# A change to a kernel

A Trainium2 kernel in raw Bass. Each change is traced through the code before it is run; then its result is given, and at the end why.

## The inputs

From the reference program:

~~~python
kernel_name = 'mk_pixart_resid_d1_seqx_r4_b9a11b'
~~~

The reference program's inputs, by name, type and shape:

~~~text
x: float32 [16, 256, 256]
ctx_1024: float32 [16, 120, 256]
condB_pt: float32 [16]
_lenS2: int32 [16]
L0_xcond_W_a: float32 [256, 256]
L0_xcond_W_c: float32 [256, 512]
L0_ffn_w12: float32 [8, 1024, 256]
L0_ffn_w3: float32 [8, 256, 512]
L0_ffn_gate_w: float32 [8, 256]
~~~

## The kernel

This version passes the check below. Parts that the changes do not touch are left out, as marked.

~~~python
import concourse.bass as bass
from concourse import mybir
from contextlib import ExitStack
F32 = mybir.dt.float32
F32R = mybir.dt.float32r
BF16 = mybir.dt.bfloat16
I32 = mybir.dt.int32
ACT = mybir.ActivationFunctionType
ALU = mybir.AluOpType
AX = mybir.AxisListType
ds = bass.ds
P = 128
NB = 16
QT = 2
D = 256
DC = D // P
L = 120
NE = 8
FH = 512
FC = FH // P
TOK = NB * QT * P
WINDOW, DEV_POW, MASKED, EPS = 16.0, 128.0, 1.0e9, 1.0e-5
META = D
IDCOL = META + NE
ROW = 272
CAP = TOK + P
XS_ROWS = NE * CAP + P
NBLK = 2 * TOK // P + NE - 1
TABW = 3
RT = 2 * QT
WE = DC * 2 * FH + FC * D
PC = 1024
EARLY = 6
LATE = NE - EARLY
WCH = 2 * PC
CHUNKS = EARLY * WE // WCH
LATEP = LATE * WE // PC
POOLP = 4
WALL = 2 * NE * WE
LATE0 = 2 * EARLY * WE
W2OFF = 2 * DC * 2 * FH
BIG = 3.0e38
CREDIT = 4
U = 4
PEEL = 8
def done(n):
    return CREDIT + 1 + n
def freed(n, ring):
    return CREDIT + 1 + n - ring
def landed(n, u):
    return (n - u) * (16 // U) + 16
def settle(engine, sem):
    engine.sem_inc(sem, 1)
def link(engine, instruction, sem, value):
    instruction.then_inc(sem, 1)
    engine.wait_ge(sem, value)
def build(nc, x_d, ctx_d, cond_d, len_d, wa_d, wc_d, w_d, gate_d, out_d):
    xs = nc.dram_tensor("expert_rows", [XS_ROWS, ROW], F32, kind="Internal").ap()
    x_v = x_d.rearrange("(b j p) d -> p b j d", j=QT, p=P)
    out_v = out_d[0:TOK, :].rearrange("(b j p) d -> p b j d", j=QT, p=P)
    with ExitStack() as ctx:
        def sem(name):
            return ctx.enter_context(nc.semaphore(name))
        def place(stack):
            return lambda name, shape, dt=F32: stack.enter_context(nc.sbuf_tensor(name, shape, dt))
        sb = place(ctx)
        ident = sb("ident", [P, P])
        tail = sb("tail", [P, ROW])
        tab = sb("tab", [1, NBLK, TABW], I32)
        tailrow = sb("tailrow", [1, NE], I32)
        with ExitStack() as two:
            sb = place(two)
            wall = sb("wall", [P, WALL], F32R)
            xb = sb("xb", [P, U, ROW])
            meta = sb("meta", [P, U, NE + 1])
            xt2 = sb("xt2", [P, 2, 2, DC, P], F32R)
            sil = sb("sil", [P, FH])
# ... lines 78 to 80 left out
        late = wall[:, LATE0:WALL].rearrange("p (q h c) -> p q h c", h=2, c=PC)
        late_raw = late[:, :, 1, :].bitcast(F32)
        with ExitStack() as one:
            sb = place(one)
            sb("early_parts", [P, LATE0])
            room = nc.sbuf_base + 2 * LATE * WE * 4
            xt = sb("x", [P, U, QT, D])
            h = sb("h", [P, 2, QT, D])
            hT = sb("hT", [P, 2, QT, DC, P])
            th = sb("th", [P, QT, D])
            wst = sb("wst", [P, WCH])
            cx = sb("cx", [P, U, DC, L])
            wa = sb("wa", [P, DC, D])
# ... lines 94 to 107 left out
            lidx = sb("lidx", [P, L])
            keep = sb("keep", [P, L])
            bias = sb("bias", [P, L])
            assert nc.sbuf_base <= room
        with ExitStack() as one:
            sb = place(one)
            sb("all_parts", [P, WALL])
            h2T = sb("h2T", [P, QT, DC, P])
            xrow = sb("xrow", [P, U * QT, ROW])
# ... lines 117 to 127 left out
            mv = sb("mv", [P, U, 4, 2])
            ve = sb("ve", [P, 4])
            rstd = sb("rstd", [P, U, 4])
            nmr = sb("nmr", [P, QT])
            mhalf = sb("mhalf", [P, 4])
            sc = sb("sc", [P, RT, NE])
            m12 = sb("m12", [P, 2, RT])
# ... lines 135 to 160 left out
        def bank(name, shape, stack):
            return stack.enter_context(nc.psum_tensor(name, shape, F32))
# ... lines 163 to 181 left out
        s_mat = sem("s_mat")
        s_x = [sem(f"s_xin{i}") for i in range(U)]
        s_cx = [sem(f"s_cx{i}") for i in range(U)]
        s_w = sem("s_w")
        s_res = [sem(f"s_res{i}") for i in range(U)]
        s_fill = sem("s_fill")
        s_scat = sem("s_scat")
        s_rows = sem("s_rows")
        s_late = sem("s_late")
        s_xb = [sem(f"s_xb{i}") for i in range(U)]
        s_add = sem("s_add")
        s_settle_pool = sem("s_settle_pool")
# ... lines 194 to 201 left out
        s_ve = sem("s_ve")
        s_rstd = sem("s_rstd")
        s_h = sem("s_h")
        s_hTp = sem("s_hTp")
        s_hT = sem("s_hT")
# ... lines 207 to 209 left out
        s_kn = sem("s_kn")
        s_vg = sem("s_vg")
        s_s = sem("s_s")
        s_t = sem("s_t")
        s_ex = sem("s_ex")
        s_ri = sem("s_ri")
        s_en = sem("s_en")
        s_eTp = sem("s_eTp")
        s_eT = sem("s_eT")
        s_o = sem("s_o")
        s_th = sem("s_th")
        s_x2 = sem("s_x2")
        s_nmr = sem("s_nmr")
        s_h2 = sem("s_h2")
        s_h2Tp = sem("s_h2Tp")
        s_h2T = sem("s_h2T")
        s_g = sem("s_g")
        s_sc = sem("s_sc")
        s_dm = sem("s_dm")
        s_e2 = sem("s_e2")
        s_occ = sem("s_occ")
        s_p = sem("s_p")
        s_pe = sem("s_pe")
        s_idx = sem("s_idx")
        s_acc = sem("s_acc")
        s_r = sem("s_r")
        s_q = sem("s_q")
        s_whi = sem("s_whi")
        s_wlo = sem("s_wlo")
# ... lines 239 to 241 left out
        s_tab = sem("s_tab")
        s_late_hi = sem("s_late_hi")
        s_late_lo = sem("s_late_lo")
        s_xtp = sem("s_xtp")
        s_meta = sem("s_meta")
        s_xhi = sem("s_xhi")
        s_xlo = sem("s_xlo")
        s_h1 = sem("s_h1")
        s_hh = sem("s_hh")
        s_sil = sem("s_sil")
        s_hid = sem("s_hid")
        s_htp = sem("s_htp")
        s_hhi = sem("s_hhi")
        s_hlo = sem("s_hlo")
        s_y = sem("s_y")
        s_yb = sem("s_yb")
        R_OPS, Q_OPS = 11, 6
        block = ctx.enter_context(nc.Block())
        def start(engine, *sems):
            for s in sems:
                engine.sem_inc(s, CREDIT)
        STEPS1 = NB + 6
        def here(n):
            return not isinstance(n, int) or 0 <= n < NB
        def pair(s, u):
            return u % 2 == 1 and here(s - 5)
        def numbered(s, u):
            return u % 2 == 0 and here(s - 6)
        def chunk(s, u):
            return u % 2 == 0 and (not isinstance(s, int) or s < 2 * CHUNKS)
        def phase1(engine, step):
            for s in range(PEEL):
                step(s, s % U)
            with engine.Fori(PEEL, NB - U + 1, U) as g:
                for u in range(U):
                    step(g + u, u)
            for s in range(NB, STEPS1):
                step(s, s % U)
        STEPS2 = NBLK + 2
        def exists(n):
            return not isinstance(n, int) or 0 <= n < NBLK
        def phase2(engine, step, peel):
            end = peel + (NBLK - peel) // U * U
            for i in range(peel):
                step(i, i % U)
            with engine.Fori(peel, end - U + 1, U) as g:
                for u in range(U):
                    step(g + u, (peel + u) % U)
            for i in range(end, STEPS2):
                step(i, i % U)
        def entry(b, column):
            return tab[0:1, ds(b, 1), column:column + 1].rearrange("a b c -> a (b c)")
        @block.sync
        def _(sp):
            sp.dma_start(cond[:, :], cond_d.rearrange("(a n) -> a n", a=1).to_broadcast([P, NB])).then_inc(s_pos, 16)
            sp.dma_start(leni[:, :], len_d.rearrange("(a n) -> a n", a=1).to_broadcast([P, NB])).then_inc(s_pos, 16)
            def load(b, u):
                if not isinstance(b, int) or b >= U:
                    sp.wait_ge(s_res[u], 4 * (b - u))
                    sp.wait_ge(s_h2, freed(b, U))
                    sp.wait_ge(s_v, freed(b, U))
                sp.dma_start(xt[:, u, :, :], x_v[:, ds(b, 1), :, :].rearrange("p b j d -> p (b j) d")).then_inc(s_x[u], 16)
                sp.dma_start(cx[:, u, :, :], ctx_d[:, ds(b, 1), :, :].rearrange("p b c l -> p (b c) l")).then_inc(s_cx[u], 16)
            def load_chunk(s):
                if not isinstance(s, int) or s >= 2:
                    sp.wait_ge(s_wlo, done(s - 1))
                sp.dma_start(wst[:, :], w_d[:, ds(s * PC, WCH)]).then_inc(s_w, 16)
            def store(b, u):
                sp.wait_ge(s_x2, done(b))
                sp.dma_start(out_v[:, ds(b, 1), :, :].rearrange("p b j d -> p (b j) d"), xt[:, u, :, :]).then_inc(s_res[u], 16)
            load(0, 0)
            sp.dma_start(wc[:, :, :], wc_d).then_inc(s_mat, 16)
            sp.dma_start(wa[:, :, :], wa_d).then_inc(s_mat, 16)
            load_chunk(0)
            sp.dma_start(gw[:, :, :], gate_d).then_inc(s_mat, 16)
            for b in range(1, U):
                load(b, b)
                if b % 2 == 0:
                    load_chunk(b)
            with sp.Fori(U, NB - U + 1, U) as g:
                for u in range(U):
                    if u % 2 == 0:
                        load_chunk(g + u)
                    store(g + (u - U), u)
                    load(g + u, u)
            load_chunk(NB)
            for b in range(NB - U, NB):
                store(b, b % U)
            for u in range(U):
                sp.wait_ge(s_res[u], 16 * (NB // U))
            sp.wait_ge(s_h2, done(NB - 1))
            sp.wait_ge(s_wlo, done(2 * CHUNKS - 1))
            sp.dma_start(late_raw, w_d[:, EARLY * WE:NE * WE].rearrange("p (q c) -> p q c", c=PC)).then_inc(s_late, 16)
            sp.dma_start(xs[NE * CAP:NE * CAP + P, :], tail[:, :]).then_inc(s_fill, 16)
            sp.dma_start(out_d[TOK:TOK + P, :], tail[:, 0:D]).then_inc(s_fill, 16)
            sp.wait_ge(s_tailrow, 1)
            for e in range(NE):
                r = sp.value_load(tailrow[0:1, e:e + 1], min_val=e * CAP, max_val=e * CAP + TOK)
                sp.dma_start(xs[ds(r, P), :], tail[:, :]).then_inc(s_fill, 16)
            sp.wait_ge(s_tab, 1)
            sp.wait_ge(s_scat, 64 * NB)
            sp.wait_ge(s_fill, 16 * (NE + 2))
            def load_block(b, u):
                r = sp.value_load(entry(b, 0), min_val=0, max_val=NE * CAP)
                sp.wait_ge(s_xtp, freed(b, U))
                sp.wait_ge(s_meta, freed(b, U))
                sp.dma_start(xb[:, u, :], xs[ds(r, P), :]).then_inc(s_xb[u], 16)
            for b in range(U):
                load_block(b, b)
# ... lines 351 to 357 left out
        def _(pool):
            start(pool, s_x2, s_rstd, s_rows)
            n = 0
            def made(instruction):
                nonlocal n
                n += 1
                link(pool, instruction, s_iota, n)
# ... lines 365 to 372 left out
            def rest():
                made(pool.memset(ones[:, :], 1.0))
                pool.affine_select(out=tri[:, :], in_=ones[:, :], compare_op=ALU.is_gt, fill=0.0,
                                   base=0, pattern=[[1, P]], channel_multiplier=-1)
                pool.iota(tokid[:, :], pattern=[[P, NB * QT]], base=0, channel_multiplier=1)
                pool.iota(ecap[:, :], pattern=[[CAP, NE]], base=0, channel_multiplier=0, **exact)
                pool.iota(rank8[:, :], pattern=[[-1, NE]], base=NE, channel_multiplier=0, **exact)
                pool.iota(j128[:, :], pattern=[[P, TOK // P]], base=0, channel_multiplier=0, **exact)
                pool.iota(biota[:, :], pattern=[[1, NBLK]], base=0, channel_multiplier=0, **exact)
                pool.memset(one8[:, :], 1.0)
                pool.memset(acc[:, :], 0.0)
                pool.memset(xrow[:, :, META:ROW], 0.0)
                made(pool.memset(tail[:, :], 0.0))
                pool.iota(tail[:, IDCOL:IDCOL + 1].bitcast(I32), pattern=[[0, 1]], base=TOK,
                          channel_multiplier=1).then_inc(s_cst, 1)
            def step(s, u):
                o, uo = s - 2, (u - 2) % U
                h_ = s - 3
                c, uc = s - 6, (u - 6) % U
                def scatter(k, j):
                    tile = uc % 2 * QT + j
                    pool.indirect_dma_start(
                        xs, bass.IndirectOffsetOnAxis(ap=idx[:, uc // 2, k, tile:tile + 1], axis=0),
                        xrow[:, uc * QT + j, :], None).then_inc(s_scat, 16)
                lo, hi = (0 if here(s) else 2), (4 if here(h_) else 2)
                if lo < hi:
                    pool.wait_ge(s_ve, done(s))
                    pool.tensor_tensor(rstd[:, u, lo:hi], ve[:, lo:hi], mhalf[:, lo:hi], ALU.pow).then_inc(s_rstd, 1)
                if isinstance(s, int) and s == 0:
                    rest()
                if here(c):
                    if not isinstance(c, int) or c > 0:
                        pool.wait_ge(s_scat, 64 * c)
                    pool.sem_inc(s_rows, 1)
                    pool.wait_ge(s_idx, done(c))
                    settle(pool, s_settle_pool)
                    scatter(0, 0)
                    scatter(1, 0)
                if here(o):
                    pool.wait_ge(s_th, done(o))
                    pool.tensor_tensor(xt[:, uo, :, :], xt[:, uo, :, :], th[:, :, :], ALU.add).then_inc(s_x2, 1)
                if here(c):
                    scatter(0, 1)
                    scatter(1, 1)
            phase1(pool, step)
            for q in range(POOLP, LATEP):
                pool.wait_ge(s_late_hi, q + 1)
                pool.tensor_tensor(late[:, q, 1, :], late_raw[:, q, :], late[:, q, 0, :].bitcast(F32),
                                   ALU.subtract).then_inc(s_late_lo, 1)
            def step2(i, u):
                k, uk = i - 2, (u - 2) % U
                if exists(k):
                    pool.wait_ge(s_yb, done(k))
                    if not isinstance(k, int) or k > 0:
                        pool.wait_ge(s_add, 16 * k)
                    settle(pool, s_settle_pool)
                    pool.indirect_dma_start(out_d, bass.IndirectOffsetOnAxis(ap=meta[:, uk, NE:NE + 1].bitcast(I32), axis=0),
                                            yb[:, uk % 2, :], None, compute_op=ALU.add).then_inc(s_add, 16)
            pool.wait_ge(s_fill, 16 * (NE + 2))
            for u in range(U):
                pool.wait_ge(s_res[u], 16 * (NB // U))
            phase2(pool, step2, 3)
        @block.scalar
        def _(act):
            start(act, s_vg, s_eT, s_hT, s_h2T, s_e2, s_whi, s_th, s_ex, s_h2, s_xhi, s_hhi, s_sil, s_yb)
            act.wait_ge(s_gdev, 2)
            act.activation(gauss[:, :], gdev[:, :], ACT.Exp, scale=-1.0 / DEV_POW).then_inc(s_gauss, 1)
            act.wait_ge(s_gauss, 1)
            def step(s, u):
                a, ua = s - 1, (u - 1) % U
                o, uo = s - 2, (u - 2) % U
                h_, uh = s - 3, (u - 3) % U
                if here(a):
                    act.wait_ge(s_hTp, done(a))
                    act.wait_ge(s_o, freed(a, 2))
                    act.activation(hT[:, ua % 2, :, :, :], psHT[:, :, :, :], ACT.Copy).then_inc(s_hT, 1)
                if here(o):
                    act.wait_ge(s_eTp, done(o))
                    act.wait_ge(s_o, freed(o, 1))
                    act.activation(eT[:, :, :], psSE[0:L, 2:4, :], ACT.Copy).then_inc(s_eT, 1)
                if chunk(s, u):
                    act.wait_ge(s_w, 8 * s + 16)
                    act.activation(wall[:, ds(s * 2 * PC, 2 * WCH)].rearrange("p (q h c) -> p q h c", h=2, c=PC)[:, :, 0, :],
                                   wst[:, :].rearrange("p (q c) -> p q c", c=PC), ACT.Copy).then_inc(s_whi, 2)
                if here(a):
                    act.wait_ge(s_t, done(a))
                    act.wait_ge(s_en, freed(a, 1))
                    for j in range(QT):
                        e = act.activation(ex[:, j, :], tS[:, j, :], ACT.Exp, bias=tmin[:, j:j + 1], scale=-1.0,
                                           accum_out=rsum[:, j:j + 1])
                    e.then_inc(s_ex, 1)
                if here(h_):
                    act.wait_ge(s_nmr, done(h_))
                    act.wait_ge(s_rows, freed(h_, U - 1))
                    for j in range(QT):
                        norm = act.activation(xrow[:, uh * QT + j, 0:D], xt[:, uh, j, :], ACT.Identity,
                                              bias=nmr[:, j:j + 1], scale=rstd[:, u, 2 + j:3 + j])
                    norm.then_inc(s_h2, 1)
                if here(o):
                    act.wait_ge(s_o, done(o))
                    act.wait_ge(s_x2, freed(o, 1))
                    act.activation(th[:, :, :], psO[:, :, :], ACT.Tanh).then_inc(s_th, 1)
                if pair(s, u):
                    act.wait_ge(s_dm, done(s - 4))
                    act.activation(e2[:, :], dm[:, :], ACT.Exp).then_inc(s_e2, 2)
                if here(s):
                    act.wait_ge(s_v, done(s))
                    act.wait_ge(s_o, freed(s, 2))
                    act.activation(vg[:, u % 2, :], psV[0:L, 0:D], ACT.Copy,
                                   scale=gauss[:, ds(s, 1)]).then_inc(s_vg, 1)
                if here(h_):
                    act.wait_ge(s_h2Tp, done(h_))
                    act.wait_ge(s_g, freed(h_, 1))
                    act.activation(h2T[:, :, :, :], psH2T[:, :, :, :], ACT.Copy).then_inc(s_h2T, 1)
            phase1(act, step)
            act.wait_ge(s_late, 16)
            for q in range(LATEP):
                act.activation(late[:, q, 0, :], late_raw[:, q, :], ACT.Copy).then_inc(s_late_hi, 1)
            def step2(i, u):
                j, k, uk = i - 1, i - 2, (u - 2) % U
                if exists(i):
                    act.wait_ge(s_xtp, done(i))
                    act.wait_ge(s_hh, freed(i, 2))
                    act.activation(xt2[:, u % 2, 0, :, :], psX[:, 0:DC, :], ACT.Copy).then_inc(s_xhi, 1)
                if exists(k):
                    act.wait_ge(s_htp, done(k))
                    act.wait_ge(s_y, freed(k, 1))
                    act.activation(ht2[:, 0, :, :], psHH[:, :, :], ACT.Copy).then_inc(s_hhi, 1)
                if exists(j):
                    act.wait_ge(s_h1, done(j))
                    act.wait_ge(s_hid, freed(j, 1))
                    act.activation(sil[:, :], psH1[:, :], ACT.Silu).then_inc(s_sil, 1)
                if exists(k):
                    e = act.value_load(entry(k, 1), min_val=0, max_val=NE - 1)
                    act.wait_ge(s_y, done(k))
                    if not isinstance(k, int) or k > 1:
                        act.wait_ge(s_add, 16 * (k - 1))
                    act.activation(yb[:, uk % 2, :], psY[:, uk % 2, 0:D], ACT.Copy,
                                   scale=meta[:, uk, ds(e, 1)]).then_inc(s_yb, 1)
            phase2(act, step2, 4)
        @block.vector
        def _(dve):
            start(dve, s_kn, s_ve, s_h, s_t, s_en, s_nmr, s_occ, s_pe, s_idx, s_acc, s_sc, s_dm, s_wlo,
                  s_meta, s_xlo, s_hid, s_hlo)
            dve.wait_ge(s_pos, 32)
            dve.wait_ge(s_cst, 2)
# ... lines 519 to 522 left out
            link(dve, dve.tensor_scalar(gdev[:, :], cond[0:L, :], pcol[0:L, 0:1], None, ALU.subtract), s_gdev, 1)
            dve.tensor_tensor(gdev[:, :], gdev[:, :], gdev[:, :], ALU.mult).then_inc(s_gdev, 1)
            d8 = rank8[:, :].unsqueeze(1).to_broadcast([P, RT, NE])
            def wide(v):
                return v.unsqueeze(2).to_broadcast([P, RT, NE])
            def step(s, u):
# ... lines 529 to 531 left out
                def r_after(n):
                    dve.wait_ge(s_r, R_OPS * (s - 5) + 2 * n)
                def q_after(n, r0):
                    dve.wait_ge(s_q, Q_OPS * r0 + 2 * n)
                if here(h_):
                    dve.wait_ge(s_x2, done(h_))
                    dve.bn_stats(bst[:, 2, :], xt[:, uh, 0, :]).then_inc(s_st2, 1)
                if here(h_):
                    dve.bn_stats(bst[:, 3, :], xt[:, uh, 1, :]).then_inc(s_st2, 1)
                if here(s):
                    dve.wait_ge(s_x[u], landed(s, u))
                    dve.bn_stats(bst[:, 0, :], xt[:, u, 0, :]).then_inc(s_st1, 1)
                    dve.bn_stats(bst[:, 1, :], xt[:, u, 1, :]).then_inc(s_st1, 1)
                if here(h_):
# ... lines 546 to 571 left out
                if lo < hi:
                    if here(h_):
                        dve.wait_ge(s_st2, 4 * h_ + 4)
                    if here(s):
                        dve.wait_ge(s_st1, 4 * s + 4)
                    dve.wait_ge(s_rstd, done(s - 1))
                    dve.tensor_scalar(ve[:, lo:hi], mv[:, u, lo:hi, 1:2].rearrange("p a b -> p (a b)"),
                                      EPS, None, ALU.add).then_inc(s_ve, 1)
                if route:
                    r_after(1)
                    dve.tensor_tensor(rt[:, :, :], sc[:, :, :], wide(m12[:, 0, :]), ALU.is_equal).then_inc(s_r, 2)
                if here(s):
                    dve.tensor_scalar(keep[:, :], lidx[:, :], first[:, ds(s, 1)], -1.0,
                                      ALU.is_ge, ALU.mult).then_inc(s_ms, 1)
                if route:
                    r_after(2)
                    dve.tensor_tensor(rk[:, :, :], rt[:, :, :], d8, ALU.mult).then_inc(s_r, 2)
                if numbered(s, u):
                    q_after(6, s - 6)
                    dve.wait_ge(s_rows, done(s - 8))
                    with nc.allow_low_precision(reason="sums of whole numbers below 2**24 are exact"):
                        dve.tensor_reduce(idx[:, (u - 6) % U // 2, :, :], q8[:, :, :, :], AX.X, ALU.add).then_inc(s_idx, 2)
                    q_after(5, s - 6)
                    dve.tensor_tensor(acc[:, :], acc[:, :], occs[:, :], ALU.add).then_inc(s_acc, 2)
                if here(s):
                    dve.wait_ge(s_ms, 3 * s + 1)
                    dve.scalar_tensor_tensor(out=keep[:, :], in0=lidx[:, :], scalar=last[:, ds(s, 1)], in1=keep[:, :],
                                             op0=ALU.is_le, op1=ALU.mult).then_inc(s_ms, 1)
                if route:
                    r_after(3)
                    dve.tensor_reduce(k12[:, 0, :], rk[:, :, :], AX.X, ALU.max).then_inc(s_r, 2)
                if here(h_):
                    dve.wait_ge(s_rstd, done(s))
                    dve.wait_ge(s_h2, freed(h_, 1))
                    dve.scalar_tensor_tensor(out=nmr[:, :], in0=mv[:, u, 2:4, 0:1].rearrange("p a b -> p (a b)"),
                                             scalar=-1.0, in1=rstd[:, u, 2:4], op0=ALU.mult, op1=ALU.mult).then_inc(s_nmr, 1)
                if route:
                    r_after(4)
                    dve.tensor_tensor(oh[:, 0, :, :], d8, wide(k12[:, 0, :]), ALU.is_equal).then_inc(s_r, 2)
                if here(a):
# ... lines 612 to 614 left out
                    for j in range(QT):
                        t = dve.tensor_tensor_reduce(out=tS[:, j, :], in0=psSE[:, j, 0:L], in1=bias[:, :],
                                                     scale=1.0, scalar=BIG, op0=ALU.add, op1=ALU.min,
                                                     accum_out=tmin[:, j:j + 1])
                    t.then_inc(s_t, 1)
                if route:
                    r_after(5)
                    dve.scalar_tensor_tensor(out=rt[:, :, :], in0=oh[:, 0, :, :], scalar=-BIG, in1=sc[:, :, :],
                                             op0=ALU.mult, op1=ALU.add).then_inc(s_r, 2)
                if here(s):
                    dve.wait_ge(s_rstd, done(s))
                    dve.wait_ge(s_hTp, freed(s, 2))
                    dve.tensor_scalar(h[:, u % 2, 0, :], xt[:, u, 0, :], mv[:, u, 0, 0:1], rstd[:, u, 0:1],
                                      ALU.subtract, ALU.mult)
                if route:
                    r_after(6)
                    dve.tensor_reduce(m12[:, 1, :], rt[:, :, :], AX.X, ALU.max).then_inc(s_r, 2)
                if here(s):
                    dve.tensor_scalar(h[:, u % 2, 1, :], xt[:, u, 1, :], mv[:, u, 1, 0:1], rstd[:, u, 1:2],
                                      ALU.subtract, ALU.mult).then_inc(s_h, 1)
                if route:
                    r_after(7)
                    dve.wait_ge(s_e2, done(s - 6))
                    dve.tensor_tensor(dm[:, :], m12[:, 1, :], m12[:, 0, :], ALU.subtract).then_inc(s_dm, 2)
                    dve.tensor_tensor(rk[:, :, :], rt[:, :, :], wide(m12[:, 1, :]), ALU.is_equal).then_inc(s_r, 2)
                if here(a):
                    dve.wait_ge(s_ex, done(a))
                    dve.reciprocal(rinv[:, :], rsum[:, :]).then_inc(s_ri, 1)
                if route:
                    r_after(8)
                    dve.tensor_tensor(rt[:, :, :], rk[:, :, :], d8, ALU.mult).then_inc(s_r, 2)
                if here(a):
                    dve.wait_ge(s_ri, a + 1)
                    dve.wait_ge(s_eTp, freed(a, 1))
                    dve.tensor_tensor(en[:, :, :], ex[:, :, :], rinv[:, :].unsqueeze(2).to_broadcast([P, QT, L]),
                                      ALU.mult).then_inc(s_en, 1)
                if route:
                    r_after(9)
                    dve.tensor_reduce(k12[:, 1, :], rt[:, :, :], AX.X, ALU.max).then_inc(s_r, 2)
                if here(s):
                    dve.wait_ge(s_ms, 3 * s + 2)
                    dve.wait_ge(s_k, done(s))
                    dve.wait_ge(s_s, freed(s, 1))
                    dve.tensor_tensor(kn[:, :, :], psK[:, :, 0:L],
                                      keep[:, :].unsqueeze(1).to_broadcast([P, DC, L]), ALU.mult).then_inc(s_kn, 1)
                if route:
                    r_after(10)
                    dve.tensor_tensor(oh[:, 1, :, :], d8, wide(k12[:, 1, :]), ALU.is_equal).then_inc(s_r, 2)
                if here(s):
                    dve.tensor_scalar(bias[:, :], keep[:, :], MASKED, MASKED, ALU.mult, ALU.add).then_inc(s_ms, 1)
                if chunk(s, u):
                    dve.wait_ge(s_whi, done(s + 1))
                    parts = wall[:, ds(s * 2 * PC, 2 * WCH)].rearrange("p (q h c) -> p q h c", h=2, c=PC)
                    dve.tensor_tensor(parts[:, :, 1, :], wst[:, :].rearrange("p (q c) -> p q c", c=PC),
                                      parts[:, :, 0, :].bitcast(F32), ALU.subtract).then_inc(s_wlo, 2)
                if route:
                    r_after(11)
                    dve.tensor_tensor(occ[:, :, :], oh[:, 0, :, :], oh[:, 1, :, :], ALU.add).then_inc(s_occ, 2)
                    dve.wait_ge(s_e2, done(s - 4))
                    dve.tensor_scalar(den[:, :], e2[:, :], 1.0, None, ALU.add).then_inc(s_q, 2)
                    dve.tensor_tensor(rt[:, :, :], oh[:, 1, :, :], wide(e2[:, :]), ALU.mult).then_inc(s_q, 2)
                    q_after(1, s - 5)
                    dve.reciprocal(p1[:, :], den[:, :]).then_inc(s_q, 2)
                    q_after(2, s - 5)
                    dve.tensor_tensor(rk[:, :, :], rt[:, :, :], oh[:, 0, :, :], ALU.add).then_inc(s_q, 2)
                    dve.wait_ge(s_occ, done(s - 4))
                    dve.tensor_reduce(occs[:, :], occ[:, :, :].rearrange("p j e -> p e j"), AX.X, ALU.add).then_inc(s_q, 2)
                    dve.tensor_copy(xrow[:, (u - 5) % U * QT:(u - 5) % U * QT + RT, IDCOL:IDCOL + 1].bitcast(I32),
# ... lines 683 to 688 left out
            def t(instruction):
                nonlocal q
                q += 1
                link(dve, instruction, s_tc, q)
# ... lines 693 to 695 left out
            NJ = TOK // P
# ... lines 697 to 707 left out
            def column(c):
                return tab[:, :, c:c + 1].rearrange("a b c -> a (b c)")
# ... lines 710 to 712 left out
            dve.tensor_copy(column(1), eb[:, :])
            dve.tensor_scalar(column(2), eb[:, :], float(2 * WE), None, ALU.mult)
            dve.tensor_scalar(column(0), rowb[:, :], float(NE * CAP), None, ALU.min).then_inc(s_tab, 1)
            for q in range(POOLP):
                dve.wait_ge(s_late_hi, q + 1)
                dve.tensor_tensor(late[:, q, 1, :], late_raw[:, q, :], late[:, q, 0, :].bitcast(F32),
                                  ALU.subtract).then_inc(s_late_lo, 1)
            def step2(i, u):
                j, k = i - 1, i - 2
                if exists(i):
                    dve.wait_ge(s_xb[u], landed(i, u))
                    if not isinstance(i, int) or i >= U:
                        dve.wait_ge(s_add, 16 * (i - U + 1))
                    dve.tensor_copy(meta[:, u, :], xb[:, u, META:IDCOL + 1]).then_inc(s_meta, 1)
                    dve.wait_ge(s_xhi, done(i))
                    dve.tensor_tensor(xt2[:, u % 2, 1, :, :], psX[:, 0:DC, :], xt2[:, u % 2, 0, :, :].bitcast(F32),
                                      ALU.subtract).then_inc(s_xlo, 1)
                if exists(k):
                    dve.wait_ge(s_hhi, done(k))
                    dve.tensor_tensor(ht2[:, 1, :, :], psHH[:, :, :], ht2[:, 0, :, :].bitcast(F32),
                                      ALU.subtract).then_inc(s_hlo, 1)
                if exists(j):
                    dve.wait_ge(s_sil, done(j))
                    dve.wait_ge(s_hh, done(j))
                    dve.wait_ge(s_htp, freed(j, 1))
                    dve.tensor_tensor(hid[:, :], sil[:, :], psH2[:, :], ALU.mult).then_inc(s_hid, 1)
            phase2(dve, step2, 4)
        @block.tensor
        def _(pe):
            start(pe, s_k, s_v, s_eTp, s_hTp, s_h2Tp, s_o, s_p, s_s, s_g, s_xtp, s_htp, s_h1, s_hh, s_y)
            pe.wait_ge(s_mat, 48)
            pe.wait_ge(s_cst, 3)
            pe.wait_ge(s_gauss, 1)
            def step(s, u):
# ... lines 747 to 750 left out
                def old_rows(j):
                    for c in range(DC):
                        pe.matmul(psO[:, j, :], hT[:, uo % 2, j, c, :], wc[:, DC + c, :], start=c == 0, stop=False)
# ... lines 754 to 801 left out
                if here(s):
                    pe.wait_ge(s_cx[u], landed(s, u))
                    pe.wait_ge(s_kn, freed(s, 1))
                    for m in range(DC):
                        for c in range(DC):
                            mm = pe.matmul(psK[:, m, 0:L], wa[:, c, m * P:(m + 1) * P], cx[:, u, c, :],
                                           start=c == 0, stop=c == DC - 1)
                    mm.then_inc(s_k, 1)
                    pe.wait_ge(s_vg, freed(s, 1))
                    for c in range(DC):
                        mm = pe.matmul(psV[0:L, 0:D], cx[:, u, c, :], wc[:, c, :], start=c == 0, stop=c == DC - 1)
                    mm.then_inc(s_v, 1)
                if here(h_):
                    pe.wait_ge(s_h2, done(h_))
                    pe.wait_ge(s_h2T, freed(h_, 1))
                    for j in range(QT):
                        for c in range(DC):
                            mm = pe.transpose(psH2T[:, j, c, :], xrow[:, uh * QT + j, c * P:(c + 1) * P], ident[:, :])
                    mm.then_inc(s_h2Tp, 1)
            phase1(pe, step)
            pe.wait_ge(s_acc, done(NB - 1))
            pe.matmul(total, ones[:, :], acc[:, :], start=True, stop=True).then_inc(s_tot, 1)
            pe.wait_ge(s_tab, 1)
            at_w12, at_w3, at_next = (pe.alloc_register(n) for n in ("at_w12", "at_w3", "at_next"))
            pe.reg_mov(at_w12, 0)
            pe.reg_mov(at_w3, 0)
            pe.reg_mov(at_next, 0)
            pe.wait_ge(s_late_lo, LATEP)
            def step2(i, u):
                j, uj = i - 1, (u - 1) % U
                k, uk = i - 2, (u - 2) % U
                limit = dict(min_val=0, max_val=2 * (NE - 1) * WE)
                if exists(i):
                    pe.wait_ge(s_xb[u], landed(i, u))
                    pe.wait_ge(s_xlo, freed(i, 1))
                    for c in range(DC):
                        mm = pe.transpose(psX[:, c, :], xb[:, u, c * P:(c + 1) * P], ident[:, :])
                    mm.then_inc(s_xtp, 1)
                if exists(k):
                    pe.wait_ge(s_hid, done(k))
                    pe.wait_ge(s_hlo, freed(k, 1))
                    for c in range(FC):
                        mm = pe.transpose(psHH[:, c, :], hid[:, c * P:(c + 1) * P], ident[:, :])
                    mm.then_inc(s_htp, 1)
                if exists(j):
                    w = pe.snap(at_w12, **limit)
                    pe.wait_ge(s_xlo, done(j))
                    for half, (dst, free, out) in enumerate(((psH1, s_sil, s_h1), (psH2, s_hid, s_hh))):
                        pe.wait_ge(free, freed(j, 1))
                        n = 0
                        for xpart, wpart in ((0, 0), (0, 1), (1, 0)):
                            for c in range(DC):
                                mm = pe.matmul(dst[:, :], xt2[:, uj % 2, xpart, c, :],
                                               wall[:, ds(w + ((2 * c + wpart) * PC + half * FH), FH)],
                                               start=n == 0, stop=n == 3 * DC - 1)
                                n += 1
                        mm.then_inc(out, 1)
                if exists(i):
                    pe.reg_load(at_next, entry(i, 2))
                if exists(k):
                    w = pe.snap(at_w3, **limit)
                    pe.wait_ge(s_yb, freed(k, 2))
                    pe.wait_ge(s_hhi, done(k))
                    n = 0
                    for hpart, wpart in ((0, 0), (0, 1), (1, 0)):
                        if hpart == 1:
                            pe.wait_ge(s_hlo, done(k))
                        for c in range(FC):
                            mm = pe.matmul(psY[:, uk % 2, 0:D], ht2[:, hpart, c, :],
                                           wall[:, ds(w + (W2OFF + wpart * PC + c * D), D)],
                                           start=n == 0, stop=n == 3 * FC - 1)
                            n += 1
                    mm.then_inc(s_y, 1)
                pe.reg_mov(at_w3, at_w12)
                pe.reg_mov(at_w12, at_next)
            phase2(pe, step2, 2)
def kernel(x, ctx_1024, condB_pt, _lenS2, L0_xcond_W_a, L0_xcond_W_c, L0_ffn_w12, L0_ffn_w3, L0_ffn_gate_w):
# ... lines 879 to 881 left out
    def chunks(a):
        return a.reshape(-1, P, a.shape[-1]).transpose(1, 0, 2)
    x, cx, wa, wc = (np.asarray(v) for v in (x, ctx_1024, L0_xcond_W_a, L0_xcond_W_c))
# ... lines 885 to 899 left out
    args = [nc.dram_tensor(k, v.shape, mybir.dt.from_np(v.dtype), kind="ExternalInput").ap() for k, v in arrays.items()]
    out = nc.dram_tensor("out_rows", (TOK + P, D), F32, kind="ExternalOutput").ap()
# ... lines 902 to 905 left out
~~~

## The check

Each version is built for the chip and then run in the instruction-level simulator with its race detector on. The run must end, and the outputs must be finite and agree with the reference within bounds. A version can fail by a data race, a semaphore race, a deadlock, NaN or inf, wrong values, a read of memory that it has not written, or a refusal by the build. The simulator fills memory that was never written with NaN and refuses most reads of bytes that still belong to an earlier tile. The race detector takes semaphore waits and drains, with what follows from them, as order. Queue order serves between TensorE's matmuls and transposes, except in the row-tile case below; on another engine it does not order a compute instruction's write after an earlier compute instruction's read, whatever the distance. It also counts as data races, when nothing orders them, two engines on one PSUM bank and 32-partition quadrant, reads included; two matmuls from different row tiles of one tiling mode into one bank and quadrant; and two Pool instructions in which different Q7 cores both read or both write the same 16 partitions, the cores being counted from each operand's start partition. A wait on an engine's compute instruction covers its earlier compute instructions. Most reads of SBUF or PSUM bytes last written under another tensor's name are refused, padding included.

## Change 1, to the kernel above

~~~diff
--- before.py
+++ after.py
@@ -35,7 +35,7 @@
 WCH = 2 * PC
 CHUNKS = EARLY * WE // WCH
 LATEP = LATE * WE // PC
-POOLP = 4
+POOLP = 2
 WALL = 2 * NE * WE
 LATE0 = 2 * EARLY * WE
 W2OFF = 2 * DC * 2 * FH
@@ -83,8 +83,7 @@
         with ExitStack() as one:
             sb = place(one)
             sb("early_parts", [P, LATE0])
-            room = nc.sbuf_base + 2 * LATE * WE * 4
-            xt = sb("x", [P, U, QT, D])
+            last_piece = nc.sbuf_base + (2 * LATE * WE - 2 * PC) * 4
             h = sb("h", [P, 2, QT, D])
             hT = sb("hT", [P, 2, QT, DC, P])
             th = sb("th", [P, QT, D])
@@ -108,7 +107,12 @@
             lidx = sb("lidx", [P, L])
             keep = sb("keep", [P, L])
             bias = sb("bias", [P, L])
-            assert nc.sbuf_base <= room
+            assert nc.sbuf_base <= last_piece
+        with ExitStack() as one:
+            sb = place(one)
+            sb("before_x", [P, WALL - 2 * PC])
+            xt = sb("x", [P, U, QT, D])
+            assert U * QT * D <= 2 * PC
         with ExitStack() as one:
             sb = place(one)
             sb("all_parts", [P, WALL])
@@ -128,7 +132,7 @@
             mv = sb("mv", [P, U, 4, 2])
             ve = sb("ve", [P, 4])
             rstd = sb("rstd", [P, U, 4])
-            nmr = sb("nmr", [P, QT])
+            nmr = sb("nmr", [P, 2, 4])
             mhalf = sb("mhalf", [P, 4])
             sc = sb("sc", [P, RT, NE])
             m12 = sb("m12", [P, 2, RT])
@@ -187,7 +191,7 @@
         s_fill = sem("s_fill")
         s_scat = sem("s_scat")
         s_rows = sem("s_rows")
-        s_late = sem("s_late")
+        s_late = [sem(f"s_late{i}") for i in range(LATEP)]
         s_xb = [sem(f"s_xb{i}") for i in range(U)]
         s_add = sem("s_add")
         s_settle_pool = sem("s_settle_pool")
@@ -242,6 +246,7 @@
         s_tab = sem("s_tab")
         s_late_hi = sem("s_late_hi")
         s_late_lo = sem("s_late_lo")
+        s_pool_lo = sem("s_pool_lo")
         s_xtp = sem("s_xtp")
         s_meta = sem("s_meta")
         s_xhi = sem("s_xhi")
@@ -268,7 +273,9 @@
         def numbered(s, u):
             return u % 2 == 0 and here(s - 6)
         def chunk(s, u):
-            return u % 2 == 0 and (not isinstance(s, int) or s < 2 * CHUNKS)
+            if not isinstance(s, int):
+                return s // 2 + 1 if u % 2 == 0 else None
+            return {0: 0, 2: 1, 3: 2}.get(s, s // 2 + 1 if s % 2 == 0 and s < NB else None)
         def phase1(engine, step):
             for s in range(PEEL):
                 step(s, s % U)
@@ -302,36 +309,46 @@
                     sp.wait_ge(s_v, freed(b, U))
                 sp.dma_start(xt[:, u, :, :], x_v[:, ds(b, 1), :, :].rearrange("p b j d -> p (b j) d")).then_inc(s_x[u], 16)
                 sp.dma_start(cx[:, u, :, :], ctx_d[:, ds(b, 1), :, :].rearrange("p b c l -> p (b c) l")).then_inc(s_cx[u], 16)
-            def load_chunk(s):
-                if not isinstance(s, int) or s >= 2:
-                    sp.wait_ge(s_wlo, done(s - 1))
-                sp.dma_start(wst[:, :], w_d[:, ds(s * PC, WCH)]).then_inc(s_w, 16)
+            def load_half(n, half):
+                if half == 0 and (not isinstance(n, int) or n > 0):
+                    sp.wait_ge(s_wlo, freed(n, 1))
+                sp.dma_start(wst[:, half * PC:(half + 1) * PC], w_d[:, ds(n * WCH + half * PC, PC)]).then_inc(s_w, 16)
             def store(b, u):
                 sp.wait_ge(s_x2, done(b))
                 sp.dma_start(out_v[:, ds(b, 1), :, :].rearrange("p b j d -> p (b j) d"), xt[:, u, :, :]).then_inc(s_res[u], 16)
             load(0, 0)
+            sp.dma_start(wa[:, :, :], wa_d).then_inc(s_mat, 16)
             sp.dma_start(wc[:, :, :], wc_d).then_inc(s_mat, 16)
-            sp.dma_start(wa[:, :, :], wa_d).then_inc(s_mat, 16)
-            load_chunk(0)
+            load(1, 1)
+            load_half(0, 0)
+            load_half(0, 1)
             sp.dma_start(gw[:, :, :], gate_d).then_inc(s_mat, 16)
-            for b in range(1, U):
-                load(b, b)
-                if b % 2 == 0:
-                    load_chunk(b)
+            load(2, 2)
+            load_half(1, 0)
+            load_half(1, 1)
+            load(3, 3)
+            load_half(2, 0)
+            load_half(2, 1)
             with sp.Fori(U, NB - U + 1, U) as g:
                 for u in range(U):
+                    b = g + u
                     if u % 2 == 0:
-                        load_chunk(g + u)
-                    store(g + (u - U), u)
-                    load(g + u, u)
-            load_chunk(NB)
+                        load_half(b // 2 + 1, 0)
+                    store(b - U, u)
+                    load(b, u)
+                    if u % 2 == 0:
+                        load_half(b // 2 + 1, 1)
             for b in range(NB - U, NB):
                 store(b, b % U)
+            def load_late(q):
+                sp.dma_start(late_raw[:, q, :], w_d[:, EARLY * WE + q * PC:EARLY * WE + (q + 1) * PC]).then_inc(s_late[q], 16)
+            sp.wait_ge(s_wlo, done(CHUNKS - 1))
+            for q in range(LATEP - 1):
+                load_late(q)
+            sp.wait_ge(s_h2, done(NB - 1))
             for u in range(U):
                 sp.wait_ge(s_res[u], 16 * (NB // U))
-            sp.wait_ge(s_h2, done(NB - 1))
-            sp.wait_ge(s_wlo, done(2 * CHUNKS - 1))
-            sp.dma_start(late_raw, w_d[:, EARLY * WE:NE * WE].rearrange("p (q c) -> p q c", c=PC)).then_inc(s_late, 16)
+            load_late(LATEP - 1)
             sp.dma_start(xs[NE * CAP:NE * CAP + P, :], tail[:, :]).then_inc(s_fill, 16)
             sp.dma_start(out_d[TOK:TOK + P, :], tail[:, 0:D]).then_inc(s_fill, 16)
             sp.wait_ge(s_tailrow, 1)
@@ -394,6 +411,11 @@
                     pool.indirect_dma_start(
                         xs, bass.IndirectOffsetOnAxis(ap=idx[:, uc // 2, k, tile:tile + 1], axis=0),
                         xrow[:, uc * QT + j, :], None).then_inc(s_scat, 16)
+                if isinstance(s, int) and s == STEPS1 - 2:
+                    for q in range(POOLP):
+                        pool.wait_ge(s_late_hi, q + 1)
+                        pool.tensor_tensor(late[:, q, 1, :], late_raw[:, q, :], late[:, q, 0, :].bitcast(F32),
+                                           ALU.subtract).then_inc(s_pool_lo, 1)
                 lo, hi = (0 if here(s) else 2), (4 if here(h_) else 2)
                 if lo < hi:
                     pool.wait_ge(s_ve, done(s))
@@ -401,9 +423,10 @@
                 if isinstance(s, int) and s == 0:
                     rest()
                 if here(c):
-                    if not isinstance(c, int) or c > 0:
+                    if not isinstance(c, int) or 0 < c <= NB - U:
                         pool.wait_ge(s_scat, 64 * c)
-                    pool.sem_inc(s_rows, 1)
+                    if not isinstance(c, int) or c <= NB - U:
+                        pool.sem_inc(s_rows, 1)
                     pool.wait_ge(s_idx, done(c))
                     settle(pool, s_settle_pool)
                     scatter(0, 0)
@@ -415,10 +438,6 @@
                     scatter(0, 1)
                     scatter(1, 1)
             phase1(pool, step)
-            for q in range(POOLP, LATEP):
-                pool.wait_ge(s_late_hi, q + 1)
-                pool.tensor_tensor(late[:, q, 1, :], late_raw[:, q, :], late[:, q, 0, :].bitcast(F32),
-                                   ALU.subtract).then_inc(s_late_lo, 1)
             def step2(i, u):
                 k, uk = i - 2, (u - 2) % U
                 if exists(k):
@@ -434,14 +453,20 @@
             phase2(pool, step2, 3)
         @block.scalar
         def _(act):
-            start(act, s_vg, s_eT, s_hT, s_h2T, s_e2, s_whi, s_th, s_ex, s_h2, s_xhi, s_hhi, s_sil, s_yb)
+            start(act, s_h, s_vg, s_eT, s_hT, s_h2T, s_e2, s_whi, s_th, s_ex, s_h2, s_xhi, s_hhi, s_sil, s_yb)
             act.wait_ge(s_gdev, 2)
             act.activation(gauss[:, :], gdev[:, :], ACT.Exp, scale=-1.0 / DEV_POW).then_inc(s_gauss, 1)
             act.wait_ge(s_gauss, 1)
+            def late_hi(pieces):
+                for q in pieces:
+                    act.wait_ge(s_late[q], 16)
+                    act.activation(late[:, q, 0, :], late_raw[:, q, :], ACT.Copy).then_inc(s_late_hi, 1)
             def step(s, u):
                 a, ua = s - 1, (u - 1) % U
                 o, uo = s - 2, (u - 2) % U
                 h_, uh = s - 3, (u - 3) % U
+                if isinstance(s, int) and s == NB + 3:
+                    late_hi(range(LATEP // 2))
                 if here(a):
                     act.wait_ge(s_hTp, done(a))
                     act.wait_ge(s_o, freed(a, 2))
@@ -450,10 +475,11 @@
                     act.wait_ge(s_eTp, done(o))
                     act.wait_ge(s_o, freed(o, 1))
                     act.activation(eT[:, :, :], psSE[0:L, 2:4, :], ACT.Copy).then_inc(s_eT, 1)
-                if chunk(s, u):
-                    act.wait_ge(s_w, 8 * s + 16)
-                    act.activation(wall[:, ds(s * 2 * PC, 2 * WCH)].rearrange("p (q h c) -> p q h c", h=2, c=PC)[:, :, 0, :],
-                                   wst[:, :].rearrange("p (q c) -> p q c", c=PC), ACT.Copy).then_inc(s_whi, 2)
+                n = chunk(s, u)
+                if n is not None:
+                    act.wait_ge(s_w, 32 * n + 32)
+                    act.activation(wall[:, ds(n * 2 * WCH, 2 * WCH)].rearrange("p (q h c) -> p q h c", h=2, c=PC)[:, :, 0, :],
+                                   wst[:, :].rearrange("p (q c) -> p q c", c=PC), ACT.Copy).then_inc(s_whi, 1)
                 if here(a):
                     act.wait_ge(s_t, done(a))
                     act.wait_ge(s_en, freed(a, 1))
@@ -462,16 +488,23 @@
                                            accum_out=rsum[:, j:j + 1])
                     e.then_inc(s_ex, 1)
                 if here(h_):
-                    act.wait_ge(s_nmr, done(h_))
+                    act.wait_ge(s_nmr, done(s))
                     act.wait_ge(s_rows, freed(h_, U - 1))
                     for j in range(QT):
                         norm = act.activation(xrow[:, uh * QT + j, 0:D], xt[:, uh, j, :], ACT.Identity,
-                                              bias=nmr[:, j:j + 1], scale=rstd[:, u, 2 + j:3 + j])
+                                              bias=nmr[:, u % 2, 2 + j:3 + j], scale=rstd[:, u, 2 + j:3 + j])
                     norm.then_inc(s_h2, 1)
                 if here(o):
                     act.wait_ge(s_o, done(o))
                     act.wait_ge(s_x2, freed(o, 1))
                     act.activation(th[:, :, :], psO[:, :, :], ACT.Tanh).then_inc(s_th, 1)
+                if here(s):
+                    act.wait_ge(s_nmr, done(s))
+                    act.wait_ge(s_hTp, freed(s, 2))
+                    for j in range(QT):
+                        norm = act.activation(h[:, u % 2, j, :], xt[:, u, j, :], ACT.Identity,
+                                              bias=nmr[:, u % 2, j:j + 1], scale=rstd[:, u, j:j + 1])
+                    norm.then_inc(s_h, 1)
                 if pair(s, u):
                     act.wait_ge(s_dm, done(s - 4))
                     act.activation(e2[:, :], dm[:, :], ACT.Exp).then_inc(s_e2, 2)
@@ -485,9 +518,8 @@
                     act.wait_ge(s_g, freed(h_, 1))
                     act.activation(h2T[:, :, :, :], psH2T[:, :, :, :], ACT.Copy).then_inc(s_h2T, 1)
             phase1(act, step)
-            act.wait_ge(s_late, 16)
-            for q in range(LATEP):
-                act.activation(late[:, q, 0, :], late_raw[:, q, :], ACT.Copy).then_inc(s_late_hi, 1)
+            late_hi(range(LATEP // 2, LATEP))
+            act.activation(sil[:, 0:1], ident[:, 0:1], ACT.Silu)
             def step2(i, u):
                 j, k, uk = i - 1, i - 2, (u - 2) % U
                 if exists(i):
@@ -512,7 +544,7 @@
             phase2(act, step2, 4)
         @block.vector
         def _(dve):
-            start(dve, s_kn, s_ve, s_h, s_t, s_en, s_nmr, s_occ, s_pe, s_idx, s_acc, s_sc, s_dm, s_wlo,
+            start(dve, s_kn, s_ve, s_t, s_en, s_nmr, s_occ, s_pe, s_idx, s_acc, s_sc, s_dm, s_wlo,
                   s_meta, s_xlo, s_hid, s_hlo)
             dve.wait_ge(s_pos, 32)
             dve.wait_ge(s_cst, 2)
@@ -600,11 +632,10 @@
                 if route:
                     r_after(3)
                     dve.tensor_reduce(k12[:, 0, :], rk[:, :, :], AX.X, ALU.max).then_inc(s_r, 2)
-                if here(h_):
+                if lo < hi:
                     dve.wait_ge(s_rstd, done(s))
-                    dve.wait_ge(s_h2, freed(h_, 1))
-                    dve.scalar_tensor_tensor(out=nmr[:, :], in0=mv[:, u, 2:4, 0:1].rearrange("p a b -> p (a b)"),
-                                             scalar=-1.0, in1=rstd[:, u, 2:4], op0=ALU.mult, op1=ALU.mult).then_inc(s_nmr, 1)
+                    dve.scalar_tensor_tensor(out=nmr[:, u % 2, lo:hi], in0=mv[:, u, lo:hi, 0:1].rearrange("p a b -> p (a b)"),
+                                             scalar=-1.0, in1=rstd[:, u, lo:hi], op0=ALU.mult, op1=ALU.mult).then_inc(s_nmr, 1)
                 if route:
                     r_after(4)
                     dve.tensor_tensor(oh[:, 0, :, :], d8, wide(k12[:, 0, :]), ALU.is_equal).then_inc(s_r, 2)
@@ -621,17 +652,9 @@
                     r_after(5)
                     dve.scalar_tensor_tensor(out=rt[:, :, :], in0=oh[:, 0, :, :], scalar=-BIG, in1=sc[:, :, :],
                                              op0=ALU.mult, op1=ALU.add).then_inc(s_r, 2)
-                if here(s):
-                    dve.wait_ge(s_rstd, done(s))
-                    dve.wait_ge(s_hTp, freed(s, 2))
-                    dve.tensor_scalar(h[:, u % 2, 0, :], xt[:, u, 0, :], mv[:, u, 0, 0:1], rstd[:, u, 0:1],
-                                      ALU.subtract, ALU.mult)
                 if route:
                     r_after(6)
                     dve.tensor_reduce(m12[:, 1, :], rt[:, :, :], AX.X, ALU.max).then_inc(s_r, 2)
-                if here(s):
-                    dve.tensor_scalar(h[:, u % 2, 1, :], xt[:, u, 1, :], mv[:, u, 1, 0:1], rstd[:, u, 1:2],
-                                      ALU.subtract, ALU.mult).then_inc(s_h, 1)
                 if route:
                     r_after(7)
                     dve.wait_ge(s_e2, done(s - 6))
@@ -662,11 +685,12 @@
                     dve.tensor_tensor(oh[:, 1, :, :], d8, wide(k12[:, 1, :]), ALU.is_equal).then_inc(s_r, 2)
                 if here(s):
                     dve.tensor_scalar(bias[:, :], keep[:, :], MASKED, MASKED, ALU.mult, ALU.add).then_inc(s_ms, 1)
-                if chunk(s, u):
-                    dve.wait_ge(s_whi, done(s + 1))
-                    parts = wall[:, ds(s * 2 * PC, 2 * WCH)].rearrange("p (q h c) -> p q h c", h=2, c=PC)
+                n = chunk(s, u)
+                if n is not None:
+                    dve.wait_ge(s_whi, done(n))
+                    parts = wall[:, ds(n * 2 * WCH, 2 * WCH)].rearrange("p (q h c) -> p q h c", h=2, c=PC)
                     dve.tensor_tensor(parts[:, :, 1, :], wst[:, :].rearrange("p (q c) -> p q c", c=PC),
-                                      parts[:, :, 0, :].bitcast(F32), ALU.subtract).then_inc(s_wlo, 2)
+                                      parts[:, :, 0, :].bitcast(F32), ALU.subtract).then_inc(s_wlo, 1)
                 if route:
                     r_after(11)
                     dve.tensor_tensor(occ[:, :, :], oh[:, 0, :, :], oh[:, 1, :, :], ALU.add).then_inc(s_occ, 2)
@@ -713,7 +737,7 @@
             dve.tensor_copy(column(1), eb[:, :])
             dve.tensor_scalar(column(2), eb[:, :], float(2 * WE), None, ALU.mult)
             dve.tensor_scalar(column(0), rowb[:, :], float(NE * CAP), None, ALU.min).then_inc(s_tab, 1)
-            for q in range(POOLP):
+            for q in range(POOLP, LATEP):
                 dve.wait_ge(s_late_hi, q + 1)
                 dve.tensor_tensor(late[:, q, 1, :], late_raw[:, q, :], late[:, q, 0, :].bitcast(F32),
                                   ALU.subtract).then_inc(s_late_lo, 1)
@@ -826,7 +850,6 @@
             pe.reg_mov(at_w12, 0)
             pe.reg_mov(at_w3, 0)
             pe.reg_mov(at_next, 0)
-            pe.wait_ge(s_late_lo, LATEP)
             def step2(i, u):
                 j, uj = i - 1, (u - 1) % U
                 k, uk = i - 2, (u - 2) % U
@@ -844,6 +867,9 @@
                         mm = pe.transpose(psHH[:, c, :], hid[:, c * P:(c + 1) * P], ident[:, :])
                     mm.then_inc(s_htp, 1)
                 if exists(j):
+                    if isinstance(j, int) and j == 0:
+                        pe.wait_ge(s_late_lo, LATEP - POOLP)
+                        pe.wait_ge(s_pool_lo, POOLP)
                     w = pe.snap(at_w12, **limit)
                     pe.wait_ge(s_xlo, done(j))
                     for half, (dst, free, out) in enumerate(((psH1, s_sil, s_h1), (psH2, s_hid, s_hh))):
~~~

### Trace

1. Hunks in order.
- `POOLP` 4→2.
- `x` moves into the last 2·PC floats under `wall`; `last_piece` replaces `room`.
- `nmr` becomes [P,2,4].
- `s_late` becomes a list of six; `s_pool_lo` is new.
- `chunk` returns a chunk number; SP loads `wst` in halves and the late weights in six pieces.
- Pool gets two late subtractions at s=20, and the last `s_scat` waits and `s_rows` increments go.
- ACT produces `h`, does late copies at s=19 and after phase 1, and gets a new write `sil[:, 0:1]`.
- DVE loses both `h` writes, forms `nmr` for both halves, and takes late pieces 2..5.
- PE waits for the late parts at j==0.

2. Sizes. WE = 2048+1024 = 3072, CHUNKS = 9, LATEP = 6, WALL = 49152 floats = 196608 B, LATE0 = 36864. The old room was 12288·4 = 49152 B including x's 8192; the new limit is 40960 B without x. This is the same bound, so the assert holds. `before_x` is 188416 B and x ends at 196608, exactly the slot of piece 5. `nmr` grows by 24 B before padding; the total cannot be formed from the printed lines.

3. Do the chunk numbers agree? ACT and DVE: s=0→0, 2→1, 3→2, 4→3, 6→4, loop s=8→5, 10→6, 12→7, 14→8; nine chunks. SP: 0, 1, 2, then b=4→3 up to b=14→8. ACT waits 32n+32: 32 for n=0, 128 for n=3, 288 for n=8. Half 0 of n waits `s_wlo` ≥ 4+n, so all older halves have landed and been read; increments of two chunks never mix. `done(n)` = 5+n matches single increments. The division `b // 2` of a loop value depends on builder behaviour that is not shown.

4. Does SP stall? `load_half(1, 0)` needs chunk 0's low part, DVE step 0; x 0..2 are already requested. `load_half(2, 0)` needs DVE step 2, x[3] already requested. At b=4, half 1 follows load(4), which needs h2 of block 0 (ACT step 3), before ACT's chunk wait of step 4. load(5) needs ACT step 4, whose chunk is already issued. No cycle.

5. `nmr` slots. The wait on `s_h2` is gone; can DVE at step s overwrite what ACT reads at s-2? At s=2, DVE step 1 has waited `s_ex` done(0), from ACT step 1, after ACT's h of step 0. At s=9, `s_x2` done(6) follows th(6) of ACT step 8, after ACT step 7. At s=18, x2(15) follows ACT step 17. The count is 19 increments for s=0..18, matching `done(s)`. Ordered.

6. `h` on ACT. `s_h` keeps its four credits through ACT's `start`. xt is loaded before `nmr` by DVE's wait on `s_x`; Pool's add into xt waits for th(o), later on ACT than h(o). rstd slot u is rewritten four steps later, behind the same chains. Whether PE asks for h(s) before it makes o(s-2), which ACT now awaits first, lies in lines 754 to 801, left out; this cannot be settled.

7. `s_rows`. The last increment is c=12, giving 4+13 = 17. ACT's need for block 15 is 5+15-3 = 17; DVE's at s=20 is done(12) = 17. Both are met. The wait at c=12 is for 768 with only 48 DMAs issued, so it is exact. SP still waits 64·NB = 1024 before phase 2 loads.

8. Late pieces. Pieces 0..4 overwrite the phase 1 buffers after `s_x2` done(15) and `s_wlo` done(8). th(15) follows o(15), so hT, cx and the score buffers are finished. Piece 5, over x, waits for `s_h2` done(15) and all `s_res`. Each piece has its own semaphore. Pool takes 0, 1 and DVE 2..5; PE waits 4 and 2. Closed for the printed tensors.

9. `act.activation(sil[:, 0:1], ident[:, 0:1], ACT.Silu)`: where is `sil`? Stack `two` is closed before the others open, so its members share addresses with them. From the base: wall 196608 B, xb 4·272·4 = 4352, meta 4·9·4 = 144, xt2 2·2·2·128·4 = 4096. sil begins at 196608+8592 (a few bytes more with padding). In the overlay: `all_parts` 196608, h2T 2·2·128·4 = 2048, then xrow 8·272·4 = 8704, spanning 2048..10752 past the wall. So sil column 0 is byte 6544 of xrow. Tile 6 spans 6528..7616, so this is tile 6, about column 4, inside normalized data. Padding to 32 B would shift it only to about column 8.

10. Who still reads tile 6? At s=21, u=1: c=15, uc=(1-6)%4=3, and `scatter(k, 0)` reads `xrow[:, 3*QT+0, :]`, tile 6, by DMA for k=0 and 1. Does ACT's write wait for these? ACT's last waits before it are `s_late[3..5]`. SP issues piece 5 after `s_wlo`, `s_h2` done(15) and `s_res`; the stores need x2(15), Pool step 17. None names `s_scat` or anything of Pool step 20 or 21. ACT's own steps 20 and 21 do nothing. Before the change, ACT's first phase 2 work waited on `s_xtp`, whose block load came after SP's `s_scat` wait of 1024, and thus after every scatter; the new write sits in front of that chain. Nothing orders the ACT write against the scatter read.

11. Timing. Pool at s=20 first does two [128,1024] subtractions, then block 14's scatters, then block 15's. ACT needs only three copies after its step 19, so sil may be written even before the scatter reads, which could also appear as a read of bytes written under another name or as a wrong row. The missing order exists on every schedule.

12. Forecast: the unordered access to xrow tile 6 by the early Silu and block 15's scatter comes first, as a data race. A refused read under sil's name is possible but depends on timing. The hidden PE order and the expression division are lesser doubts.

Verdict before the run: it fails with a data race (chance of passing: 6 in 100).

### Result

The version read memory that it had not written, or went out of bounds.

~~~text
RuntimeError: Attempt to read data for sbuf tensor xrow (id: 46) accessed memory that's potentially conflicting with
  - sil (line 65, 
~~~

## Trying a fix

Steps 9 to 11 found this: the message, cut after `sil (line 65, `, names `xrow` as read and `sil` as conflicting owner. The new Silu writes `sil[:, 0:1]` inside tile 6 before block 15's scatters have read it. The write needs the final `s_scat` count, 64·16 = 1024.

~~~diff
--- before.py
+++ after.py
@@ -520,4 +520,5 @@
             phase1(act, step)
             late_hi(range(LATEP // 2, LATEP))
+            act.wait_ge(s_scat, 64 * NB)
             act.activation(sil[:, 0:1], ident[:, 0:1], ACT.Silu)
             def step2(i, u):
~~~

Block 15's last scatters bring `s_scat` to 1024, so every read of `xrow` precedes the early Silu. Their path needs only ACT work issued before this wait, so no cycle arises. The first full `sil` write follows `s_xhi` of block 0 through DVE and PE, which covers the early one. No space is added. A race in left-out lines that the refusal hid is the remaining risk, and a moderate one. Chance of passing: 84 in 100.

The patched version passed the check.

The run confirms that ordering the early Silu after all scatters clears the refused read; the patched version was not run on a chip. The patch cures the fault. The count also covers tile 7's scatters, which do not touch `sil[:, 0:1]`. It gives up the overlap of the early Silu with the last scatters, while the rest of the change stays. No other printed place shows the same slip.

## Why change 1 failed

The check refuses most reads of bytes last written under another tensor's name, and queue order on ACT says nothing about a DMA that Pool issues. Before the change, ACT's first write of `sil` waited for `s_h1`, behind PE's transpose of a block that SP loads only after `s_scat` reaches `64 * NB`.

A chip would be harmed too whenever the write wins: one feature column of those scattered rows would hold a Silu result. The Trainium skill's overview page calls unsynchronised access to the same memory a real hazard.

The trace in hindsight. Steps 9 and 10 found the right lines, tile and missing order. Step 12 and the verdict chose the wrong report. Step 11 said `sil` "may be written even before the scatter reads" and named the refused read as a possible form, yet step 12 put the race first and left the refused read as a matter of timing. The simulator checks ownership at the read itself, and no step followed that timing through.

The printed code bore on that timing. At `STEPS1 - 2` Pool first waits for `s_late_hi` and runs `POOLP` = 2 subtractions of 1024 elements. It then issues block 14's four scatters before block 15's, with an `s_idx` wait in each step. From its step 19 on, ACT has six 1024-element copies with their `s_late` waits, and step 19's `e2` exponential, before the Silu.

At the GPSIMD page's roughly 2.6 cycles per element for two inputs, Pool needs about 4.4 µs for the subtractions alone. ACT's six copies take about 6 µs at 0.83 ns per element and a fixed cost near 0.2 µs each, so these figures do not settle which side is first. Block 14's four scatters come on top on Pool's side, so the refused read deserved at least as much weight as the race. Step 6's open PE order concerns lines that the patched version keeps, and it passed.

To carry over. When any write is moved or added ahead of the waits that guarded it, such as an early dummy activation, place its output's bytes against every overlaid tensor and find the order that covers the last accesses to them, DMA reads included. If the write can win, a refused read under the other tensor's name is as possible a report as a race.
